# Cross-attention with residual, then a top-two routed expert feed-forward layer

A Trainium2 kernel in raw Bass, and a series of changes to it. Each change is traced through the code, then its result is given.

The attention phase walks over pairs of batches, sixteen heads per pair, one head per slot; PE makes transposes, projections and scores in PSUM banks, and most fp32 matmul operands are split into a `_hi` and a `_lo` float32r part that are multiplied in three products. Scalar makes the `_hi` parts and the exponentials, Vector most of the `_lo` parts, the layer statistics and the reciprocals, and Pool the inverse deviations and the scaling of `probs`, a ring of four slots. The result goes to `x1_dram`, and the expert phase then runs a shared expert and the routed experts over chunks of 512 tokens, fetching the next expert's weights meanwhile. Within a phase, the order between engines comes from counting semaphores written by hand; `consts_ready` counts the start-up constants made by Pool and Vector.

## The inputs

The reference program's inputs, by name, type and shape:

~~~text
x: float32 [32, 112, 256]
ctx_768: float32 [32, 375, 192]
L0_xattn_Wq: float32 [256, 512]
L0_xattn_Wk: float32 [192, 512]
L0_xattn_Wv: float32 [192, 512]
L0_xattn_Wout: float32 [512, 256]
L0_xattn_bout: float32 [256]
L0_ffn_Wr: float32 [256, 8]
L0_ffn_rb: float32 [8]
L0_ffn_W1: float32 [8, 256, 512]
L0_ffn_W2: float32 [8, 512, 256]
L0_ffn_W3: float32 [8, 256, 512]
L0_ffn_Ws1: float32 [256, 512]
L0_ffn_Ws2: float32 [512, 256]
L0_ffn_Ws3: float32 [256, 512]
~~~

## The kernel

This version passes the check below. Parts that the changes do not touch are left out, as marked.

~~~python
from contextlib import ExitStack
import concourse.bass as bass
from concourse import mybir
F32 = mybir.dt.float32
F32R = mybir.dt.float32r
U32 = mybir.dt.uint32
ALU = mybir.AluOpType
ACT = mybir.ActivationFunctionType
AX = mybir.AxisListType
EPS = 1e-5
def wait(eng, sem, count):
    if not isinstance(count, int) or count > 0:
        eng.wait_ge(sem, count)
PROLOGUE = ["xt0", "xt1", "c0", "c1", "k0", "k1", "k2", "k3", "v0", "v1", "q0", "v2", "q1"]
EVEN = [["c0", "c1"], ["k0", "k1"], ["k2"], ["k3", "v0"], ["v1"], ["wout"], ["v2"], ["xt0", "xt1"]]
ODD = [["c0", "c1"], ["k0", "k1"], ["k2"], ["k3", "v0"], ["v1"], ["wout", "q0"], ["v2"], ["q1"]]
def slots_of(p, odd, last):
    full = ODD if odd else EVEN
    drop = set()
    if not odd and isinstance(p, int) and p == 0:
        drop.add("wout")
    if last:
# ... lines 23 to 26 left out
def names_of(p, odd, last):
    return [u for slot in slots_of(p, odd, last) for u in slot]
# ... lines 29 to 38 left out
def unit_count(p, odd, last, name):
    return first_unit(p, odd, last)[0] + names_of(p, odd, last).index(name) + 1
def split_count(p, odd, last, name):
    names = names_of(p, odd, last)
    return first_unit(p, odd, last)[1] + sum(u != "wout" for u in names[: names.index(name)]) + 1
def bank_of(p, odd, last, name):
    q = p if isinstance(p, int) else 1
    return (unit_count(q, odd, last, name) - 1) % 2
# ... lines 47 to 52 left out
def build(nc, x, ctx, Wq, Wk, Wv, Wout, bout, Wr, rb, W1, W2, W3, Ws1, Ws2, Ws3, out):
    B, N, D = x.shape
    _, M, C = ctx.shape
    INNER = Wq.shape[1]
    HEADS, DH = 8, INNER // 8
    E, _, H = W1.shape
    TOKENS = B * N
    KR = 125
    KT = M // KR
    ME = M + 1
    CT = C - 128
    PAIRS = B // 2
    N2 = 2 * N
    assert KT * KR == M and CT == 64 and DH == 64 and D == 256 and B % 2 == 0
    QSCALE = DH ** -0.5
    RSCALE = D ** -0.5
    TILES = TOKENS // 128
    CHUNK = 512
    CHUNKS = TOKENS // CHUNK
    TC = CHUNK // 128
    MH = H // 128
    PIECES = 6
# ... lines 75 to 77 left out
    x1_dram = nc.dram_tensor("x1_scratch", (TOKENS, D), F32, kind="Internal").ap()
    top = ExitStack()
    sb = lambda name, shape, dt=F32, at=top: at.enter_context(nc.sbuf_tensor(name, shape, dt))
    sem = lambda name: top.enter_context(nc.semaphore(name))
    with top:
# ... lines 83 to 86 left out
        bank = [top.enter_context(nc.psum_tensor(f"bank{i}", [128, 512], F32)) for i in range(8)]
# ... lines 88 to 92 left out
            eng.dma_start(stage[:, 0:1024].rearrange("p (k n) -> p k n", k=2),
                          w1.rearrange("(k p) n -> p k n", p=128)).then_inc(s, 16)
            eng.dma_start(stage[:, 1024:2048].rearrange("p (k n) -> p k n", k=2),
                          w3.rearrange("(k p) n -> p k n", p=128)).then_inc(s, 16)
            eng.dma_start(stage[:, 2048:3072].rearrange("p (k n) -> p k n", k=4),
                          w2.rearrange("(k p) n -> p k n", p=128)).then_inc(s, 16)
        attention(nc, locals())
        experts(nc, locals())
def attention(nc, g):
    (x, ctx, Wq, Wk, Wv, Wout, bout, Ws1, Ws2, Ws3) = (g[k] for k in "x ctx Wq Wk Wv Wout bout Ws1 Ws2 Ws3".split())
    (N, D, M, ME, INNER, HEADS, DH, KR, KT, CT, PAIRS, N2, QSCALE) = (
        g[k] for k in "N D M ME INNER HEADS DH KR KT CT PAIRS N2 QSCALE".split())
    (stage, w_hi1, w_lo1, ident, bank, weights_in, bout_in, x1_stored, sw_hi, sw_lo, x1_dram, load_expert, PIECES) = (
        g[k] for k in "stage w_hi1 w_lo1 ident bank weights_in bout_in x1_stored sw_hi sw_lo x1_dram load_expert PIECES".split())
    W1, W2, W3 = g["W1"], g["W2"], g["W3"]
    own = ExitStack()
    sb = lambda name, shape, dt=F32: own.enter_context(nc.sbuf_tensor(name, shape, dt))
    sem = lambda name: own.enter_context(nc.semaphore(name))
    with own:
        wq_hi, wq_lo = sb("wq_hi", [128, 2, INNER], F32R), sb("wq_lo", [128, 2, INNER], F32R)
        wk_hi, wk_lo = sb("wk_hi", [128, 2, INNER], F32R), sb("wk_lo", [128, 2, INNER], F32R)
        wv_hi, wv_lo = sb("wv_hi", [128, 2, INNER], F32R), sb("wv_lo", [128, 2, INNER], F32R)
        wo_hi, wo_lo = sb("wo_hi", [128, 4, D], F32R), sb("wo_lo", [128, 4, D], F32R)
        bout_sb = sb("bout_sb", [N, D])
        x_in = sb("x_in", [N, 2, D])
        xn = sb("xn", [N, 2, D])
        stats = sb("stats", [N, 2, 6])
        mean_var = sb("mean_var", [N, 2, 2])
        var_eps = sb("var_eps", [N, 2])
        minus_half, eps = sb("minus_half", [N, 2]), sb("eps", [N, 2])
        rstd = sb("rstd", [N, 2])
        xT_hi, xT_lo = sb("xT_hi", [128, 2, N2], F32R), sb("xT_lo", [128, 2, N2], F32R)
        ctx_in = [sb(f"ctx_in{i}", [KR, KT, 256]) for i in range(2)]
        cT_hi, cT_lo = sb("cT_hi", [128, ME], F32R), sb("cT_lo", [128, ME], F32R)
        cT_tail = sb("cT_tail", [128, ME], F32R)
        q_hi, q_lo = sb("q_hi", [128, 2, HEADS, N], F32R), sb("q_lo", [128, 2, HEADS, N], F32R)
        k_hi = [sb(f"k_hi{i}", [128, 4, ME], F32R) for i in range(2)]
        k_lo = [sb(f"k_lo{i}", [128, 4, ME], F32R) for i in range(2)]
        v_hi = [sb(f"v_hi{i}", [KR, KT, INNER], F32R) for i in range(2)]
        v_lo = [sb(f"v_lo{i}", [KR, KT, INNER], F32R) for i in range(2)]
        probs = sb("probs", [N, 4, M])
        neg_max, row_sum, inv_sum = sb("neg_max", [N, 16]), sb("row_sum", [N, 16]), sb("inv_sum", [N, 16])
        pT_hi = sb("pT_hi", [KR, 2, KT, 2, N], F32R)
        pT_lo = sb("pT_lo", [KR, 2, KT, 2, N], F32R)
        oT_hi = [sb(f"oT_hi{i}", [128, 4, N], F32R) for i in range(2)]
        oT_lo = [sb(f"oT_lo{i}", [128, 4, N], F32R) for i in range(2)]
        x_res = [sb(f"x_res{i}", [N, D]) for i in range(2)]
        x1 = [sb(f"x1_{i}", [N, D]) for i in range(2)]
        S_BANK, PT_BANK, O_BANK, U_BANK = bank[0:2], bank[2:4], bank[4:6], bank[6:8]
        x_loaded = sem("x_loaded")
        ctx_loaded = [sem("ctx_loaded0"), sem("ctx_loaded1")]
        res_loaded = [sem("res_loaded0"), sem("res_loaded1")]
        consts_ready, ident_zero = sem("consts_ready"), sem("ident_zero")
        aw_hi, aw_lo = sem("aw_hi"), sem("aw_lo")
        stats_done, var_ready, var_eps_ready, rstd_ready, xn_ready = (
            sem(n) for n in "stats_done var_ready var_eps_ready rstd_ready xn_ready".split())
        unit_made, unit_hi, unit_done = sem("unit_made"), sem("unit_hi"), sem("unit_done")
        res_biased = sem("res_biased")
        scores_made, max_ready, exp_ready, inv_ready, probs_ready = (
            sem(n) for n in "scores_made max_ready exp_ready inv_ready probs_ready".split())
        pT_made, pT_hi_ready, pT_ready = sem("pT_made"), sem("pT_hi_ready"), sem("pT_ready")
        o_made, o_hi_ready, o_ready = sem("o_made"), sem("o_hi_ready"), sem("o_ready")
        AW = [("q", 0), ("q", 1), ("k", 0), ("k", 1), ("v", 0), ("v", 1), ("o", 0), ("o", 1)]
        HI = {"q": wq_hi, "k": wk_hi, "v": wv_hi, "o": wo_hi}
        LO = {"q": wq_lo, "k": wk_lo, "v": wv_lo, "o": wo_lo}
        def piece(t, kind, i):
            return t[:, 2 * i:2 * i + 2, :] if kind == "o" else t[:, i, :]
        def staged(n, kind):
            s = stage[:, n * 512:(n + 1) * 512]
            return s.rearrange("p (k n) -> p k n", k=2) if kind == "o" else s
# ... lines 163 to 167 left out
        def ctx_rows(b):
            return ctx[bass.ds(b, 1), :, :].rearrange("o (t r) c -> r (o t) c", r=KR)
        def batch_of(b):
            return x[bass.ds(b, 1), :, :].rearrange("o r d -> (o r) d")
        def x_rows(b, n):
            return x[bass.ds(b, n), :, :].rearrange("b r d -> r b d")
        block = own.enter_context(nc.Block())
        @block.sync
        def _(sp):
# ... lines 177 to 192 left out
            sp.dma_start(stage[:, 3072:4096].rearrange("p (k n) -> p k n", k=4),
                         Wout.rearrange("(k p) n -> p k n", p=128)).then_inc(weights_in[0], 16)
            sp.dma_start(bout_sb[:], bout.rearrange("(o d) -> o d", o=1).to_broadcast([N, D])).then_inc(bout_in, 16)
            load_ctx(1, 1)
            sp.dma_start(x_res[0][:], x[0]).then_inc(res_loaded[0], 16)
# ... lines 198 to 201 left out
            load_ctx(2, 0)
            sp.wait_ge(aw_hi, len(AW))
            sp.wait_ge(aw_lo, len(AW))
            load_expert(sp, Ws1, Ws3, Ws2, weights_in[1])
            def store(b, i, count):
                sp.wait_ge(unit_done, count)
                sp.dma_start(x1_dram[bass.ds(b * N, N), :], x1[i][:]).then_inc(x1_stored[i], 16)
            def body(p, last):
                first = isinstance(p, int) and p == 0
                two_more = not isinstance(p, int) or p + 2 < PAIRS
                if not last:
                    sp.wait_ge(unit_made, unit_count(p, False, last, "c1"))
                    load_ctx(2 * p + 3, 1)
                if not first:
                    store(2 * p - 1, 1, unit_count(p, False, last, "wout"))
                    sp.dma_start(x_res[1][:], batch_of(2 * p + 1)).then_inc(res_loaded[1], 16)
                if two_more:
                    sp.wait_ge(xn_ready, p + 2)
                    sp.dma_start(x_in[:], x_rows(2 * p + 4, 2)).then_inc(x_loaded, 16)
                    sp.wait_ge(unit_made, unit_count(p, True, last, "c1"))
                    load_ctx(2 * p + 4, 0)
                store(2 * p, 0, unit_count(p, True, last, "wout"))
                if not last:
                    sp.dma_start(x_res[0][:], batch_of(2 * p + 2)).then_inc(res_loaded[0], 16)
            body(0, False)
            with sp.Fori(1, PAIRS - 2) as p:
                body(p, False)
            body(PAIRS - 2, False)
            body(PAIRS - 1, True)
            sp.wait_ge(unit_done, unit_count(PAIRS - 1, True, True, "wout") + 1)
            sp.dma_start(x1_dram[(2 * PAIRS - 1) * N:2 * PAIRS * N, :], x1[1][:]).then_inc(x1_stored[1], 16)
            for i in range(2):
                sp.wait_ge(x1_stored[i], 16 * PAIRS)
            sp.wait_ge(sw_hi, PIECES)
            sp.wait_ge(sw_lo, PIECES)
            load_expert(sp, W1[0], W3[0], W2[0], weights_in[2])
        @block.gpsimd
        def _(pool):
            pool.memset(ident[:], 0.0).then_inc(ident_zero, 1)
            pool.memset(minus_half[:], -0.5).then_inc(consts_ready, 1)
            pool.memset(eps[:], EPS).then_inc(consts_ready, 1)
            pool.wait_ge(ident_zero, 1)
            pool.affine_select(out=ident[:], in_=ident[:], compare_op=ALU.not_equal, fill=1.0, base=0,
                               pattern=[[-1, 128]], channel_multiplier=1).then_inc(consts_ready, 1)
            def rstd_of(n):
                pool.wait_ge(var_ready, n)
                pool.tensor_tensor(var_eps[:], mean_var[:, :, 1], eps[:], ALU.add).then_inc(var_eps_ready, 1)
                pool.wait_ge(var_eps_ready, n)
                pool.tensor_tensor(rstd[:], var_eps[:], minus_half[:], ALU.pow).then_inc(rstd_ready, 1)
            def add_bout(i, n):
                pool.wait_ge(res_loaded[i], 16 * n)
                pool.tensor_tensor(x_res[i][:], x_res[i][:], bout_sb[:], ALU.add).then_inc(res_biased, 1)
            pool.wait_ge(consts_ready, 12)
            rstd_of(1)
            pool.wait_ge(bout_in, 16)
            add_bout(0, 1)
            add_bout(1, 1)
            def body(p, last):
                for s in range(16):
                    pool.wait_ge(inv_ready, 16 * p + s + 1)
                    pool.tensor_tensor(probs[:, s % 4, :], probs[:, s % 4, :],
                                       inv_sum[:, s:s + 1].to_broadcast([N, M]), ALU.mult).then_inc(probs_ready, 1)
                    if s == 2 and not last:
                        rstd_of(p + 2)
                    if s in (1, 9) and not (isinstance(p, int) and p == 0):
                        add_bout(s // 8, p + 1)
                if isinstance(p, int) and p == 0:
                    pool.wait_ge(weights_in[1], 48)
                    for j in range(PIECES):
                        cols = slice(j * 512, (j + 1) * 512)
                        pool.wait_ge(sw_hi, j + 1)
                        pool.tensor_tensor(w_lo1[:, cols], stage[:, cols], w_hi1[:, cols].bitcast(F32),
                                           ALU.subtract).then_inc(sw_lo, 1)
            rounds(pool, body)
        @block.scalar
        def _(act):
            act.wait_ge(weights_in[0], 16 * 9)
            for n, (kind, i) in enumerate(AW):
                act.activation(piece(HI[kind], kind, i), staged(n, kind), ACT.Copy).then_inc(aw_hi, 1)
            def unit(n_made, name, b, ps):
                act.wait_ge(unit_made, n_made)
                if name[0] == "x":
                    j = int(name[2])
                    act.activation(xT_hi[:, :, j * N:(j + 1) * N],
                                   ps[:, 0:2 * N].rearrange("p (k n) -> p k n", k=2), ACT.Copy).then_inc(unit_hi, 1)
                elif name == "c0":
                    act.activation(cT_hi[:, 0:M], ps[:, 0:M], ACT.Copy).then_inc(unit_hi, 1)
                elif name == "c1":
                    act.activation(cT_tail[:, 0:M], ps[:, 0:M], ACT.Copy).then_inc(unit_hi, 1)
                elif name[0] == "q":
                    m0 = 2 * int(name[1])
# ... lines 293 to 311 left out
            def slot(p, last, s, lead):
# ... lines 313 to 315 left out
                if lead:
                    act.wait_ge(max_ready, gh + 1)
                    wait(act, pT_made, gh - 3)
                    act.activation(probs[:, s % 4, :], S_BANK[s % 2][0:N, 0:M], ACT.Exp, bias=neg_max[:, s:s + 1],
                                   accum_out=row_sum[:, s:s + 1]).then_inc(exp_ready, 1)
                names = [u for u in slots_of(p, bool(odd), last)[s % 8]] if lead else []
# ... lines 322 to 335 left out
                        unit(unit_count(p, bool(odd), last, name), name, 1 - odd,
                             U_BANK[bank_of(p, bool(odd), last, name)])
                if s % 2 == 0 and not (first and s < 4):
                    o_part(8 * p + s // 2 - 2, (s // 2 - 2) % 8)
            def body(p, last):
                for s in range(16):
                    slot(p, last, s, True)
                if isinstance(p, int) and p == 0:
                    act.wait_ge(weights_in[1], 48)
                    for j in range(PIECES):
                        cols = slice(j * 512, (j + 1) * 512)
                        act.activation(w_hi1[:, cols], stage[:, cols], ACT.Copy).then_inc(sw_hi, 1)
            rounds(act, body)
            for s in range(16, 19):
                slot(PAIRS - 1, True, s, False)
        @block.vector
        def _(dve):
            for t in (q_hi, q_lo):
                for half in range(2):
                    dve.memset(t[64 * half:64 * half + 64, :, :, :].rearrange(
                        "p b (m e) n -> p (b m) e n", e=2)[:, :, 1 - half, :].bitcast(F32), 0.0).then_inc(consts_ready, 1)
            dve.memset(wk_lo[64:128, 1, :].bitcast(F32), 0.0).then_inc(consts_ready, 1)
            dve.memset(wv_lo[64:128, 1, :].bitcast(F32), 0.0).then_inc(consts_ready, 1)
            for t in (cT_hi, cT_lo, cT_tail):
                dve.memset(t[:, M:ME].bitcast(F32), 0.0).then_inc(consts_ready, 1)
            def statistics(n):
                dve.wait_ge(x_loaded, 16 * n)
                dve.bn_stats(stats[:, 0, :], x_in[:, 0, :])
                dve.bn_stats(stats[:, 1, :], x_in[:, 1, :]).then_inc(stats_done, 1)
                dve.wait_ge(aw_hi, 1)
                dve.wait_ge(stats_done, n)
                dve.bn_aggr(mean_var[:, 0, :], stats[:, 0, :])
                dve.bn_aggr(mean_var[:, 1, :], stats[:, 1, :]).then_inc(var_ready, 1)
            def normed(n):
                dve.wait_ge(rstd_ready, n)
                dve.wait_ge(var_ready, n)
                for j in range(2):
                    last = dve.tensor_scalar(xn[:, j, :], x_in[:, j, :], mean_var[:, j, 0:1], rstd[:, j:j + 1],
                                             ALU.subtract, ALU.mult)
                last.then_inc(xn_ready, 1)
            statistics(1)
            normed(1)
            dve.wait_ge(weights_in[0], 16 * 9)
            for n, (kind, i) in enumerate(AW):
                dve.wait_ge(aw_hi, n + 1)
                rows = slice(0, 64) if kind in "kv" and i == 1 else slice(0, 128)
                dve.tensor_tensor(piece(LO[kind], kind, i)[rows], staged(n, kind)[rows],
                                  piece(HI[kind], kind, i)[rows].bitcast(F32), ALU.subtract).then_inc(aw_lo, 1)
            def unit(n_hi, name, b, ps):
                dve.wait_ge(unit_hi, n_hi)
                if name[0] == "x":
                    cols = slice(int(name[2]) * N, (int(name[2]) + 1) * N)
                    dve.tensor_tensor(xT_lo[:, :, cols], ps[:, 0:2 * N].rearrange("p (k n) -> p k n", k=2),
                                      xT_hi[:, :, cols].bitcast(F32), ALU.subtract).then_inc(unit_done, 1)
                elif name == "c0":
                    dve.tensor_tensor(cT_lo[:, 0:M], ps[:, 0:M], cT_hi[:, 0:M].bitcast(F32), ALU.subtract).then_inc(unit_done, 1)
                elif name == "c1":
                    dve.tensor_tensor(cT_tail[64:128, 0:M], ps[64:128, 0:M], cT_tail[64:128, 0:M].bitcast(F32),
                                      ALU.subtract).then_inc(unit_done, 1)
                elif name[0] == "q":
                    m0 = 2 * int(name[1])
                    for half in range(2):
                        rows = slice(64 * half, 64 * half + 64)
                        for m in range(2):
                            head = 2 * (m0 + m) + half
                            last = dve.scalar_tensor_tensor(
                                q_lo[rows, :, head, :],
                                ps[rows, m * N2:(m + 1) * N2].rearrange("p (b n) -> p b n", b=2), QSCALE,
                                q_hi[rows, :, head, :].bitcast(F32), ALU.mult, ALU.subtract)
                    last.then_inc(unit_done, 1)
                elif name[0] == "k":
# ... lines 407 to 413 left out
            def residual(count, i, n_res, n_store, ps):
                dve.wait_ge(unit_made, count)
                dve.wait_ge(res_biased, n_res)
                wait(dve, x1_stored[i], 16 * n_store)
                dve.tensor_tensor(x1[i][:], ps[0:N, 0:D], x_res[i][:], ALU.add).then_inc(unit_done, 1)
            for n, name in enumerate(PROLOGUE):
                unit(n + 1, name, 0, U_BANK[n % 2])
            def slot(p, last, s, lead):
# ... lines 422 to 445 left out
                if lead:
                    dve.wait_ge(exp_ready, gh + 1)
                    dve.reciprocal(inv_sum[:, s:s + 1], row_sum[:, s:s + 1]).then_inc(inv_ready, 1)
                if len(names) > 1:
                    run(names[1])
# ... lines 451 to 461 left out
            def body(p, last):
                for s in range(16):
                    slot(p, last, s, True)
# ... lines 465 to 470 left out
        def _(pe):
            def product(o, pairs):
                for n, (lhsT, rhs) in enumerate(pairs):
                    mm = pe.matmul(o, lhsT, rhs, start=(n == 0), stop=(n == len(pairs) - 1))
                return mm
            def unit(count, name, b, ps):
                wait(pe, unit_done, count - 2)
                if name[0] == "x":
                    j = int(name[2])
                    for k in range(2):
                        mm = pe.transpose(ps[:, k * N:(k + 1) * N], xn[:, j, k * 128:(k + 1) * 128], ident[0:N, 0:N])
                elif name[0] == "c":
                    c = int(name[1]) * 128
                    for t in range(KT):
                        mm = pe.transpose(ps[:, t * KR:(t + 1) * KR], ctx_in[b][:, t, c:c + 128], ident[0:KR, 0:KR])
                elif name[0] == "q":
                    for m in range(2):
                        cols = slice((2 * int(name[1]) + m) * 128, (2 * int(name[1]) + m + 1) * 128)
                        mm = product(ps[:, m * N2:(m + 1) * N2],
                                     [(w[:, k, cols], v[:, k, :]) for k in range(2)
                                      for w, v in ((wq_hi, xT_hi), (wq_hi, xT_lo), (wq_lo, xT_hi))])
                elif name[0] == "k":
                    cols = slice(int(name[1]) * 128, int(name[1]) * 128 + 128)
                    mm = product(ps[:, 0:ME], [(wk_hi[:, 0, cols], cT_hi[:]), (wk_hi[:, 0, cols], cT_lo[:]),
                                              (wk_lo[:, 0, cols], cT_hi[:]), (wk_hi[:, 1, cols], cT_tail[:]),
                                              (wk_lo[:, 1, cols], cT_tail[:])])
                elif name[0] == "v":
                    r = slice(int(name[1]) * KR, (int(name[1]) + 1) * KR)
                    mm = product(ps[0:KR, :], [(cT_hi[:, r], wv_hi[:, 0, :]), (cT_lo[:, r], wv_hi[:, 0, :]),
                                               (cT_hi[:, r], wv_lo[:, 0, :]), (cT_tail[:, r], wv_hi[:, 1, :]),
                                               (cT_tail[:, r], wv_lo[:, 1, :])])
                elif name == "wout":
                    mm = product(ps[0:N, 0:D], [(o[b][:, k, :], w[:, k, :]) for k in range(4)
                                                for o, w in ((oT_hi, wo_hi), (oT_lo, wo_hi), (oT_hi, wo_lo))])
                mm.then_inc(unit_made, 1)
            pe.wait_ge(consts_ready, 12)
            for n, name in enumerate(PROLOGUE):
                if name == "xt0":
                    pe.wait_ge(xn_ready, 1)
                if name == "c0":
                    pe.wait_ge(ctx_loaded[0], 32)
                if name == "k0":
                    pe.wait_ge(aw_lo, len(AW))
                    pe.wait_ge(unit_done, n)
                if name == "q0":
                    pe.wait_ge(unit_done, PROLOGUE.index("xt1") + 1)
                unit(n + 1, name, 0, U_BANK[n % 2])
            def slot(p, last, s, lead):
                gh = 16 * p + s
                odd = bool(s // 8)
                first = isinstance(p, int) and p == 0
                h = s % 8
                if lead:
                    if s < 8:
                        pe.wait_ge(unit_done, kv_count(p, False, last, "q0" if h < 4 else "q1"))
                        pe.wait_ge(unit_done, kv_count(p, False, last, "k3"))
                    else:
                        pe.wait_ge(unit_done, kv_count(p, True, last, f"k{h // 2}"))
                    wait(pe, exp_ready, gh - 1)
                    i, m = int(odd), h // 2
                    product(S_BANK[s % 2][0:N, 0:ME], [(q_hi[:, i, h, :], k_hi[i][:, m, :]),
                                                      (q_hi[:, i, h, :], k_lo[i][:, m, :]),
                                                      (q_lo[:, i, h, :], k_hi[i][:, m, :])]).then_inc(scores_made, 1)
                names = slots_of(p, odd, last)[s % 8] if lead else []
                def run(name):
# ... lines 536 to 549 left out
                if not (first and s < 2) and s < 18:
                    t = s - 2
                    pe.wait_ge(probs_ready, gh - 1)
                    wait(pe, pT_ready, gh - 3)
                    for kt in range(KT):
                        mm = pe.transpose(PT_BANK[t % 2][0:KR, kt * N:(kt + 1) * N],
                                          probs[:, t % 4, kt * KR:(kt + 1) * KR], ident[0:N, 0:N])
                    mm.then_inc(pT_made, 1)
                if len(names) > 1:
# ... lines 559 to 572 left out
            def body(p, last):
                for s in range(16):
                    slot(p, last, s, True)
# ... lines 576 to 581 left out
def experts(nc, g):
# ... lines 583 to 588 left out
    sb = lambda name, shape, dt=F32: own.enter_context(nc.sbuf_tensor(name, shape, dt))
    sem = lambda name: own.enter_context(nc.semaphore(name))
    with own:
# ... lines 592 to 595 left out
        stats = sb("stats2", [128, TC, 6])
        mean_var = sb("mean_var2", [128, TC, 2])
        var_eps, rstd, minus_half = sb("var_eps2", [128, TC]), sb("rstd2", [128, TC]), sb("minus_half2", [128, TC])
        xT_hi, xT_lo = sb("x2T_hi", [128, 2, TILES * 128], F32R), sb("x2T_lo", [128, 2, TILES * 128], F32R)
        hT_hi = [sb(f"hT_hi{i}", [128, MH, CHUNK], F32R) for i in range(2)]
# ... lines 601 to 617 left out
        H_BANK, Y_BANK, X_BANK = (bank[0:2], bank[2:4]), bank[4:6], bank[6:8]
        x1_loaded = [sem(f"x1_loaded{c}") for c in range(CHUNKS)]
        router_in = sem("router_in")
        consts = sem("consts2")
        stats_done, var_ready, var_eps_ready, rstd_ready, xn_ready = (
            sem(n + "2") for n in "stats_done var_ready var_eps_ready rstd_ready xn_ready".split())
        xT_made, xT_hi_ready, xT_ready = sem("xT_made"), sem("xT_hi_ready"), sem("xT_ready")
        wr_hi_ready, wr_ready = sem("wr_hi_ready"), sem("wr_ready")
# ... lines 626 to 634 left out
        LAST_PAIR = E // 2 - 1
        def shared(step):
            for c in range(CHUNKS):
                step(c, c, 1, None, c, c > 0)
# ... lines 639 to 650 left out
        def parity(n_static):
            return n_static % 2
        block = own.enter_context(nc.Block())
        @block.sync
        def _(sp):
            x1_rows = x1_dram.rearrange("(t p) d -> p t d", p=128)
            for c in range(CHUNKS):
                sp.dma_start(acc[:, c * TC:(c + 1) * TC, :], x1_rows[:, c * TC:(c + 1) * TC, :]).then_inc(x1_loaded[c], 16)
                if c == 0:
                    sp.dma_start(wr[:], Wr.rearrange("(k p) e -> p k e", p=128)).then_inc(router_in, 16)
                    sp.dma_start(rb_sb[:], rb.rearrange("(o e) -> o e", o=1).to_broadcast([128, E])).then_inc(router_in, 16)
            def fetch(e, n):
                sp.wait_ge(piece_hi, PIECES * n)
                sp.wait_ge(piece_lo, PIECES * n)
                load_expert(sp, *(w[bass.ds(e, 1), :, :].rearrange("o d h -> (o d) h") for w in (W1, W3, W2)),
                            weights_in[2])
            with sp.Fori(1, E) as e:
                fetch(e, e)
            out_rows = outf.rearrange("(t p) d -> p t d", p=128)
            for c in range(CHUNKS):
                sp.wait_ge(y_added, TILES * E + TC * (c + 1))
                sp.dma_start(out_rows[:, c * TC:(c + 1) * TC, :], acc[:, c * TC:(c + 1) * TC, :]).then_inc(out_stored, 16)
            sp.wait_ge(out_stored, 16 * CHUNKS)
        @block.gpsimd
        def _(pool):
            pool.memset(minus_half[:], -0.5).then_inc(consts, 1)
            pool.iota(iota[:], pattern=[[1, E]], base=0, channel_multiplier=0,
                      allow_small_or_imprecise_dtypes=True).then_inc(consts, 1)
            pool.memset(share[:, 0, :], 1.0).then_inc(consts, 1)
            pool.wait_ge(consts, 3)
            def rstd_of(c):
                pool.wait_ge(var_ready, c + 1)
                pool.tensor_scalar(var_eps[:], mean_var[:, :, 1], EPS, 1.0, ALU.add, ALU.mult).then_inc(var_eps_ready, 1)
                pool.wait_ge(var_eps_ready, c + 1)
                pool.tensor_tensor(rstd[:], var_eps[:], minus_half[:], ALU.pow).then_inc(rstd_ready, 1)
            def lo_of_hidden(n, s):
                for m in range(MH):
                    pool.wait_ge(h_hi_ready, MH * n + m + 1)
                    pool.tensor_tensor(hT_lo[s][:, m, :], hidden[:, m % 2, :], hT_hi[s][:, m, :].bitcast(F32),
                                       ALU.subtract).then_inc(h_ready, 1)
            def lo_of_piece(n, j, buf):
                pool.wait_ge(piece_hi, PIECES * n + j + 1)
                cols = bass.ds(j * 512, 512)
                pool.tensor_tensor(w_lo[buf][:, cols], stage[:, cols], w_hi[buf][:, cols].bitcast(F32),
                                   ALU.subtract).then_inc(piece_lo, 1)
            rstd_of(0)
            for c in range(CHUNKS):
                lo_of_hidden(c, c % 2)
                if c > 0:
                    lo_of_piece(0, c - 1, 0)
                if c + 1 < CHUNKS:
                    rstd_of(c + 1)
            def step(n, c, buf, e, k, prev, last):
                lo_of_hidden(n, (CHUNKS + CHUNKS * buf + k) % 2)
                if k > 0 and not (last and buf == 1):
                    lo_of_piece(e + 1, c - 1, 1 - buf)
            routed(pool, step)
        @block.scalar
        def _(act):
            act.wait_ge(router_in, 32)
            act.activation(wr_hi[:], wr[:], ACT.Copy).then_inc(wr_hi_ready, 1)
            def hi_of_x(c):
                for k in range(2):
                    act.wait_ge(xT_made, 2 * c + k + 1)
                    act.activation(xT_hi[:, k, c * CHUNK:(c + 1) * CHUNK], X_BANK[k][:], ACT.Copy).then_inc(xT_hi_ready, 1)
            def units(n, s):
                for m in range(MH):
                    act.wait_ge(a3_made, MH * n + m + 1)
                    act.activation(tanh[:, m % 2, :], H_BANK[0][m % 2][:], ACT.Tanh, scale=0.5).then_inc(tanh_ready, 1)
                    act.wait_ge(hidden_ready, MH * n + m + 1)
                    act.activation(hT_hi[s][:, m, :], hidden[:, m % 2, :], ACT.Copy).then_inc(h_hi_ready, 1)
            def hi_of_piece(n, j, buf):
                if not isinstance(j, int) or j == 0:
                    act.wait_ge(weights_in[2], 48 * (n + 1))
                cols = bass.ds(j * 512, 512)
                act.activation(w_hi[buf][:, cols], stage[:, cols], ACT.Copy).then_inc(piece_hi, 1)
            hi_of_x(0)
            for c in range(CHUNKS):
                units(c, c % 2)
                if c > 0:
                    hi_of_piece(0, c - 1, 0)
                if c + 1 < CHUNKS:
                    hi_of_x(c + 1)
            act.wait_ge(chosen_ready, 1)
            act.activation(chosen[:], chosen[:], ACT.Exp).then_inc(chosen_exp, 1)
            def step(n, c, buf, e, k, prev, last):
                units(n, (CHUNKS + CHUNKS * buf + k) % 2)
                if k > 0 and not (last and buf == 1):
                    if k == 1:
                        act.wait_ge(y_made, TILES * (e + 1))
                    hi_of_piece(e + 1, c - 1, 1 - buf)
            routed(act, step)
        @block.vector
        def _(dve):
            dve.wait_ge(wr_hi_ready, 1)
            dve.tensor_tensor(wr_lo[:], wr[:], wr_hi[:].bitcast(F32), ALU.subtract).then_inc(wr_ready, 1)
            def statistics(c):
# ... lines 748 to 752 left out
                for t in range(TC):
                    last = dve.bn_aggr(mean_var[:, t, :], stats[:, t, :])
                last.then_inc(var_ready, 1)
            def normed(c):
                dve.wait_ge(rstd_ready, c + 1)
                wait(dve, xT_made, 2 * c)
                for t in range(TC):
                    last = dve.tensor_scalar(xn[:, t, :], acc[:, c * TC + t, :], mean_var[:, t, 0:1],
                                             rstd[:, t:t + 1], ALU.subtract, ALU.mult)
                last.then_inc(xn_ready, 1)
            def lo_of_x(c):
# ... lines 764 to 768 left out
            def link(count):
                dve.wait_ge(route, count)
            def routing(c):
                t = slice(c * TC, (c + 1) * TC)
                dve.wait_ge(logits_made, c + 1)
                dve.tensor_scalar(logits[:, t, :], X_BANK[0][:, 0:TC * E].rearrange("p (t e) -> p t e", e=E),
                                  RSCALE, None, ALU.mult).then_inc(logits_ready, 1)
                dve.wait_ge(logits_ready, c + 1)
                dve.tensor_tensor(biased[:, t, :], logits[:, t, :],
                                  rb_sb[:].rearrange("p (o e) -> p o e", o=1).to_broadcast([128, TC, E]),
                                  ALU.add).then_inc(route, 1)
                link(3 * c + 1)
                for i in range(c * TC, (c + 1) * TC):
# ... lines 782 to 787 left out
            def units(n, s):
                for m in range(MH):
# ... lines 790 to 792 left out
                    dve.scalar_tensor_tensor(gate[:], tanh[:, m % 2, :], 1.0, H_BANK[0][m % 2][:],
                                             ALU.add, ALU.mult).then_inc(gate_ready, 1)
                    dve.wait_ge(gate_ready, count)
                    dve.wait_ge(a1_made, count)
                    wait(dve, h_ready, count - 2)
                    dve.scalar_tensor_tensor(hidden[:, m % 2, :], gate[:], 0.5, H_BANK[1][m % 2][:],
                                             ALU.mult, ALU.mult).then_inc(hidden_ready, 1)
            def add_y(n, c, e):
                for t in range(TC):
# ... lines 802 to 804 left out
                    dve.scalar_tensor_tensor(dst, Y_BANK[t % 2][:, 0:D],
                                             share[:, bass.ds(e, 1), at].rearrange("p a b -> p (a b)"), dst,
                                             ALU.mult, ALU.add).then_inc(y_added, 1)
            def shares():
                n = 3 * CHUNKS
                link(n)
                dve.tensor_copy(top_atf[:], top_at[:, :, 0:2]).then_inc(route, 1)
                link(n + 1)
                all_e = iota[:].rearrange("p (o e) -> p o e", o=1).to_broadcast([128, TILES, E])
                for i in range(2):
                    last = dve.tensor_tensor(pick[:, i], all_e, top_atf[:, :, i:i + 1].to_broadcast([128, TILES, E]),
                                             ALU.is_equal)
                last.then_inc(route, 1)
                link(n + 2)
                for i in range(2):
                    last = dve.tensor_tensor(picked[:, i], pick[:, i], logits[:], ALU.mult)
                last.then_inc(route, 1)
                link(n + 3)
                for i in range(2):
                    last = dve.tensor_reduce(chosen[:, i, :], picked[:, i], AX.X, ALU.add)
                last.then_inc(route, 1)
                link(n + 4)
# ... lines 827 to 831 left out
                dve.wait_ge(chosen_exp, 1)
                dve.tensor_tensor(total[:], chosen[:, 0, :], chosen[:, 1, :], ALU.add).then_inc(route, 1)
                link(n + 6)
                dve.reciprocal(total_inv[:], total[:]).then_inc(route, 1)
                link(n + 7)
                for i in range(2):
                    last = dve.tensor_tensor(chosen[:, i, :], chosen[:, i, :], total_inv[:], ALU.mult)
                last.then_inc(route, 1)
                link(n + 8)
                for i in range(2):
                    last = dve.tensor_tensor(picked[:, i], pick[:, i],
                                             chosen[:, i, :].rearrange("p (t o) -> p t o", o=1).to_broadcast([128, TILES, E]),
                                             ALU.mult)
                last.then_inc(route, 1)
                link(n + 9)
                dve.tensor_tensor(share[:, 1:, :].rearrange("p e t -> p t e"), picked[:, 0], picked[:, 1],
                                  ALU.add).then_inc(route, 1)
                link(n + 10)
            statistics(0)
# ... lines 851 to 874 left out
        def _(pe):
            def product(o, pairs):
                for n, (lhsT, rhs) in enumerate(pairs):
                    mm = pe.matmul(o, lhsT, rhs, start=(n == 0), stop=(n == len(pairs) - 1))
                return mm
            def transposed(c):
                pe.wait_ge(xn_ready, c + 1)
                wait(pe, xT_ready, 2 * c)
                wait(pe, logits_ready, c)
                for k in range(2):
                    for t in range(TC):
                        mm = pe.transpose(X_BANK[k][:, t * 128:(t + 1) * 128], xn[:, t, k * 128:(k + 1) * 128], ident[:])
                    mm.then_inc(xT_made, 1)
            def router(c):
                for t in range(TC):
                    tok = slice((c * TC + t) * 128, (c * TC + t + 1) * 128)
                    mm = product(X_BANK[0][:, t * E:(t + 1) * E],
                                 [(v[:, k, tok], w[:, k, :]) for k in range(2)
                                  for v, w in ((xT_hi, wr_hi), (xT_lo, wr_hi), (xT_hi, wr_lo))])
                mm.then_inc(logits_made, 1)
            def up(n, c, buf):
                tok = bass.ds(c * CHUNK, CHUNK)
                for m in range(MH):
                    wait(pe, hidden_ready, MH * n + m - 1)
                    for o, base, made in ((H_BANK[0], 1024, a3_made), (H_BANK[1], 0, a1_made)):
                        cols = [slice(base + k * 512 + m * 128, base + k * 512 + m * 128 + 128) for k in range(2)]
                        product(o[m % 2][:], [(w[:, cols[k]], v[:, k, tok]) for k in range(2)
                                              for w, v in ((w_hi[buf], xT_hi), (w_hi[buf], xT_lo), (w_lo[buf], xT_hi))]
                                ).then_inc(made, 1)
            def down(n, buf, s):
                pe.wait_ge(h_ready, MH * (n + 1))
                for t in range(TC):
                    wait(pe, y_added, TC * n + t - 1)
                    tok = slice(t * 128, (t + 1) * 128)
                    w2 = [slice(2048 + k * D, 2048 + (k + 1) * D) for k in range(MH)]
                    product(Y_BANK[t % 2][:, 0:D],
                            [(h[s][:, k, tok], w[buf][:, w2[k]]) for k in range(MH)
                             for h, w in ((hT_hi, w_hi), (hT_lo, w_hi), (hT_hi, w_lo))]).then_inc(y_made, 1)
            transposed(0)
            pe.wait_ge(wr_ready, 1)
            for c in range(CHUNKS):
                pe.wait_ge(xT_ready, 2 * c + 2)
                router(c)
                up(c, c, 1)
                if c + 1 < CHUNKS:
                    transposed(c + 1)
                if c > 0:
                    down(c - 1, 1, (c - 1) % 2)
            def step(n, c, buf, e, k, prev, last):
                if k == 0:
                    pe.wait_ge(piece_lo, PIECES * (e + 1))
                s = (CHUNKS + CHUNKS * buf + k) % 2
                up(n, c, buf)
                down(n - 1, 1 - buf if k == 0 else buf, 1 - s)
            routed(pe, step)
            down(CHUNKS * (E + 1) - 1, 1, (2 * CHUNKS + CHUNKS - 1) % 2)
_INS = ['x', 'ctx_768', 'L0_xattn_Wq', 'L0_xattn_Wk', 'L0_xattn_Wv', 'L0_xattn_Wout', 'L0_xattn_bout',
        'L0_ffn_Wr', 'L0_ffn_rb', 'L0_ffn_W1', 'L0_ffn_W2', 'L0_ffn_W3', 'L0_ffn_Ws1', 'L0_ffn_Ws2', 'L0_ffn_Ws3']
def kernel(**inputs):
# ... lines 934 to 939 left out
    for name in _INS:
        a = _np.ascontiguousarray(inputs[name])
        arrays[f"in_{name}"] = a
        args.append(nc.dram_tensor(f"in_{name}", a.shape, _mybir.dt.from_np(a.dtype), kind="ExternalInput").ap())
    out = nc.dram_tensor("out_0", inputs["x"].shape, _mybir.dt.float32, kind="ExternalOutput").ap()
# ... lines 945 to 948 left out
~~~

## The check

Each version is built for the chip and then run in the instruction-level simulator with its race detector on. The run must end, and the outputs must be finite and agree with the reference within bounds. A version can fail by a data race (a PSUM bank conflict among them), a semaphore race, a deadlock, NaN or inf, wrong values, a read of memory that it has not written, or a refusal by the build. The simulator fills memory that was never written with NaN and refuses most reads of bytes that still belong to an earlier tile.

## Change 1, to the kernel above

~~~diff
--- before.py
+++ after.py
@@ -119,7 +119,7 @@
         stats = sb("stats", [N, 2, 6])
         mean_var = sb("mean_var", [N, 2, 2])
         var_eps = sb("var_eps", [N, 2])
-        minus_half, eps = sb("minus_half", [N, 2]), sb("eps", [N, 2])
+        minus_half = sb("minus_half", [N, 2])
         rstd = sb("rstd", [N, 2])
         xT_hi, xT_lo = sb("xT_hi", [128, 2, N2], F32R), sb("xT_lo", [128, 2, N2], F32R)
         ctx_in = [sb(f"ctx_in{i}", [KR, KT, 256]) for i in range(2)]
@@ -239,19 +239,18 @@
         def _(pool):
             pool.memset(ident[:], 0.0).then_inc(ident_zero, 1)
             pool.memset(minus_half[:], -0.5).then_inc(consts_ready, 1)
-            pool.memset(eps[:], EPS).then_inc(consts_ready, 1)
             pool.wait_ge(ident_zero, 1)
             pool.affine_select(out=ident[:], in_=ident[:], compare_op=ALU.not_equal, fill=1.0, base=0,
                                pattern=[[-1, 128]], channel_multiplier=1).then_inc(consts_ready, 1)
             def rstd_of(n):
                 pool.wait_ge(var_ready, n)
-                pool.tensor_tensor(var_eps[:], mean_var[:, :, 1], eps[:], ALU.add).then_inc(var_eps_ready, 1)
+                pool.tensor_scalar(var_eps[:], mean_var[:, :, 1], EPS, 1.0, ALU.add, ALU.mult).then_inc(var_eps_ready, 1)
                 pool.wait_ge(var_eps_ready, n)
                 pool.tensor_tensor(rstd[:], var_eps[:], minus_half[:], ALU.pow).then_inc(rstd_ready, 1)
             def add_bout(i, n):
                 pool.wait_ge(res_loaded[i], 16 * n)
                 pool.tensor_tensor(x_res[i][:], x_res[i][:], bout_sb[:], ALU.add).then_inc(res_biased, 1)
-            pool.wait_ge(consts_ready, 12)
+            pool.wait_ge(consts_ready, 11)
             rstd_of(1)
             pool.wait_ge(bout_in, 16)
             add_bout(0, 1)
@@ -259,8 +258,8 @@
             def body(p, last):
                 for s in range(16):
                     pool.wait_ge(inv_ready, 16 * p + s + 1)
-                    pool.tensor_tensor(probs[:, s % 4, :], probs[:, s % 4, :],
-                                       inv_sum[:, s:s + 1].to_broadcast([N, M]), ALU.mult).then_inc(probs_ready, 1)
+                    pool.tensor_scalar(probs[:, s % 4, :], probs[:, s % 4, :], inv_sum[:, s:s + 1], 1.0,
+                                       ALU.mult, ALU.mult).then_inc(probs_ready, 1)
                     if s == 2 and not last:
                         rstd_of(p + 2)
                     if s in (1, 9) and not (isinstance(p, int) and p == 0):
@@ -362,7 +361,6 @@
                 dve.wait_ge(x_loaded, 16 * n)
                 dve.bn_stats(stats[:, 0, :], x_in[:, 0, :])
                 dve.bn_stats(stats[:, 1, :], x_in[:, 1, :]).then_inc(stats_done, 1)
-                dve.wait_ge(aw_hi, 1)
                 dve.wait_ge(stats_done, n)
                 dve.bn_aggr(mean_var[:, 0, :], stats[:, 0, :])
                 dve.bn_aggr(mean_var[:, 1, :], stats[:, 1, :]).then_inc(var_ready, 1)
@@ -503,7 +501,7 @@
                     mm = product(ps[0:N, 0:D], [(o[b][:, k, :], w[:, k, :]) for k in range(4)
                                                 for o, w in ((oT_hi, wo_hi), (oT_lo, wo_hi), (oT_hi, wo_lo))])
                 mm.then_inc(unit_made, 1)
-            pe.wait_ge(consts_ready, 12)
+            pe.wait_ge(consts_ready, 11)
             for n, name in enumerate(PROLOGUE):
                 if name == "xt0":
                     pe.wait_ge(xn_ready, 1)
~~~

The change drops the `eps` tile and its memset, lowers both `consts_ready` waits from 12 to 11, rewrites two Pool operations as `tensor_scalar`, and removes the `aw_hi` wait from `statistics`. Two things are to be checked: whether exactly eleven increments of `consts_ready` remain, covering `minus_half` and `ident`, and whether the remaining waits in `statistics` order every access to `stats` and `mean_var`.

Two increments of `consts_ready` remain on Pool: the `minus_half` memset and the `affine_select` that finishes `ident`. Vector adds nine: four memsets over `q_hi` and `q_lo`, one each for `wk_lo` and `wv_lo`, three for `cT_hi`, `cT_lo` and `cT_tail`. That makes 11, and both waits ask for 11, so each passes only after all of them. `EPS` is an immediate, so nothing reads `eps`.

In `statistics` the second `bn_stats` raises `stats_done`. The Trainium skill's page PSUM — Partial Sum Buffer calls Vector's queue strict FIFO, so `dve.wait_ge(stats_done, n)` covers both writes of `stats`. At n = 1 `mean_var` has no earlier reader. `normed(1)` follows on the same queue and waits for `rstd_ready` 1, raised after Pool's read. For later pairs `sp.wait_ge(xn_ready, p + 2)` holds load p + 3 of `x_in` until the previous `normed` has read `mean_var`, and `statistics` waits for that load.

The `probs` scaling keeps its `inv_ready` wait, and its second factor is 1.0. No access loses its order.

Verdict: it passes the check.

Result: the version passed the check.

## Change 2, on top of change 1

~~~diff
--- before.py
+++ after.py
@@ -258,8 +258,8 @@
             def body(p, last):
                 for s in range(16):
                     pool.wait_ge(inv_ready, 16 * p + s + 1)
-                    pool.tensor_scalar(probs[:, s % 4, :], probs[:, s % 4, :], inv_sum[:, s:s + 1], 1.0,
-                                       ALU.mult, ALU.mult).then_inc(probs_ready, 1)
+                    pool.tensor_tensor(probs[:, s % 4, :], probs[:, s % 4, :],
+                                       inv_sum[:, s:s + 1].to_broadcast([N, M]), ALU.mult).then_inc(probs_ready, 1)
                     if s == 2 and not last:
                         rstd_of(p + 2)
                     if s in (1, 9) and not (isinstance(p, int) and p == 0):
~~~

The change makes Pool scale `probs` by `tensor_tensor` with `inv_sum` broadcast along the free dimension, in place of `tensor_scalar` with `inv_sum` as a per-partition operand. Two things are to be checked: whether the broadcast `inv_sum[:, s:s + 1]` gives every element of a row its own reciprocal, and whether `inv_ready` and `probs_ready` still order the in-place write of `probs` against its producers and readers.

Scalar's exponential sums each row into column s of `row_sum` through `accum_out`, and Vector's `reciprocal` writes column s of `inv_sum`: one value per partition, a partition being one query row. `inv_sum[:, s:s + 1].to_broadcast([N, M])` repeats that value along the free dimension only. Each of the M elements of a row is therefore multiplied by its own row's reciprocal.

With gh = 16 * p + s, Vector waits for `exp_ready` gh + 1 before the reciprocal raises `inv_ready`, and Pool waits for `inv_ready` 16 * p + s + 1. The exponential's write of slot `s % 4` thus precedes Pool's in-place write. `probs_ready` is carried by that write. PE transposes head gh - 2 behind `pe.wait_ge(probs_ready, gh - 1)`, exactly that head's count. Scalar refills the slot of head gh - 4 behind `wait(act, pT_made, gh - 3)`, the count of that head's transposes.

Column s of `inv_sum` is rewritten sixteen heads later, behind an exponential that needs `pT_made` gh + 13, long after Pool's read. Both places hold.

Verdict: it passes the check.

Result: the version passed the check.

## Change 3, to the kernel above

~~~diff
--- before.py
+++ after.py
@@ -251,7 +251,7 @@
             def add_bout(i, n):
                 pool.wait_ge(res_loaded[i], 16 * n)
                 pool.tensor_tensor(x_res[i][:], x_res[i][:], bout_sb[:], ALU.add).then_inc(res_biased, 1)
-            pool.wait_ge(consts_ready, 12)
+            pool.wait_ge(consts_ready, 11)
             rstd_of(1)
             pool.wait_ge(bout_in, 16)
             add_bout(0, 1)
~~~

The change lowers Pool's wait on `consts_ready` before `rstd_of(1)` from 12 to 11, while the number of increments stays as it was. Two things are to be checked: whether a count of 11, with the waits inside `rstd_of`, guarantees that the memsets of `minus_half` and `eps` have finished, and whether every reader of `ident` and the zeroed tiles is ordered by a wait of its own.

Twelve instructions raise `consts_ready`. Pool has the `minus_half` memset, the `eps` memset and the `affine_select`; Vector has four memsets over `q_hi` and `q_lo`, two over `wk_lo` and `wv_lo`, three over `cT_hi`, `cT_lo` and `cT_tail`. By the Trainium skill's page TensorE: Matmul & The Clock Gate, Vector and each Pool core are strict FIFO, so the one increment missing at 11 is the last of an engine: Vector's `cT_tail` memset or Pool's `affine_select`. Either set contains `minus_half` and `eps`. Yet Vector's memsets wait for nothing and the `affine_select` only for `ident_zero`, so no line settles which set satisfies `pool.wait_ge(consts_ready, 11)`.

Apart from Pool's own `affine_select`, PE alone reads `ident` and the zeroed parts of the tiles, behind `pe.wait_ge(consts_ready, 12)`, which needs all twelve. In `rstd_of` Pool reads `mean_var` behind `var_ready`, its own `var_eps` behind `var_eps_ready`, and otherwise only `eps` and `minus_half`.

A chip would compute the same values either way. The check still counts a wait that two different sets of unordered increments can satisfy as a semaphore race, and this wait is one.

Verdict: it fails with a semaphore race.

Result: the version failed with a semaphore race.

~~~text
SemaphoreRace: Pool (I-208) waits for semaphore $113 consts_ready >= 11, which can be met by Pool (I-201) (incremented it to 1), DVE (I-1022) (incremented it to 2), Pool (I-202) (incremented it to 3), DVE (I-1023) (incremented it to 4), DVE (I-1024) (incremented it to 5), DVE (I-1025) (incremented it to 6), DVE (I-1026) (incremented it to 7), DVE (I-1027) (incremented it to 8), DVE (I-1028) (incremented it to 9), Pool (I-204) (incremented it to 10), DVE (I-1029) (incremented it to 11) and also by Pool (I-201) (incremented it to 1), DVE (I-1022) (incremented it to 2), Pool (I-202) (incremented it to 3), DVE (I-1023) (incremented it to 4), DVE (I-1024) (incremented it to 5), DVE (I-1025) (incremented it to 6), DVE (I-1026) (incremented it to 7), DVE (I-1027) (incremented it to 8), DVE (I-1028) (incremented it to 9), DVE (I-1029) (incremented it to 11), DVE (I-1030) (incremented it to 12): on hardware the wait may pass after either.
~~~

## Change 4, to the kernel above

~~~diff
--- before.py
+++ after.py
@@ -245,7 +245,7 @@
                                pattern=[[-1, 128]], channel_multiplier=1).then_inc(consts_ready, 1)
             def rstd_of(n):
                 pool.wait_ge(var_ready, n)
-                pool.tensor_tensor(var_eps[:], mean_var[:, :, 1], eps[:], ALU.add).then_inc(var_eps_ready, 1)
+                pool.tensor_scalar(var_eps[:], mean_var[:, :, 1], EPS, 1.0, ALU.add, ALU.mult).then_inc(var_eps_ready, 1)
                 pool.wait_ge(var_eps_ready, n)
                 pool.tensor_tensor(rstd[:], var_eps[:], minus_half[:], ALU.pow).then_inc(rstd_ready, 1)
             def add_bout(i, n):
~~~

The change makes `rstd_of` add the immediate `EPS` with a `tensor_scalar` that also multiplies by 1.0, in place of a `tensor_tensor` that reads `eps`. Two things are to be checked: whether the two-operation form leaves in `var_eps` the variance plus `EPS` for both columns, and whether the memset of `eps`, kept without a reader, still supplies the increment that both waits for 12 on `consts_ready` need.

The source `mean_var[:, :, 1]` and the destination `var_eps[:]` are both N by 2, one column per batch of the pair. Each element becomes (variance + `EPS`) * 1.0. `EPS` is 1e-5, the value that the memset puts in `eps`, and a product with 1.0 changes nothing, so both columns hold the same sums as with the tile. `pool.wait_ge(var_ready, n)` still stands before the read of what `bn_aggr` wrote, and the new instruction carries the increment of `var_eps_ready` that `pool.wait_ge(var_eps_ready, n)` needs before the `pow`.

Pool still raises `consts_ready` three times: the `minus_half` memset, the `eps` memset and the `affine_select`. Vector raises it nine times: four for `q_hi` and `q_lo`, two for `wk_lo` and `wv_lo`, three for `cT_hi`, `cT_lo` and `cT_tail`. The total is 12 and both waits ask for 12, so one set alone can meet them: all of the increments.

That set covers `minus_half` for the `pow` and `ident` for PE. The `eps` memset writes a tile that no other instruction touches.

Verdict: it passes the check.

Result: the version passed the check.

## Change 5, on top of change 4

~~~diff
--- before.py
+++ after.py
@@ -251,7 +251,7 @@
             def add_bout(i, n):
                 pool.wait_ge(res_loaded[i], 16 * n)
                 pool.tensor_tensor(x_res[i][:], x_res[i][:], bout_sb[:], ALU.add).then_inc(res_biased, 1)
-            pool.wait_ge(consts_ready, 12)
+            pool.wait_ge(consts_ready, 2)
             rstd_of(1)
             pool.wait_ge(bout_in, 16)
             add_bout(0, 1)
~~~

The change lowers Pool's wait on `consts_ready` before `rstd_of(1)` from 12 to 2, while Pool and Vector make the same increments as before. Two things are to be checked: whether the memset of `minus_half` is ordered before the `pow` that reads it, given which increments can make up a count of 2, and whether Pool relies on that wait for any other tile.

Pool's queue holds the `ident` memset, which raises only `ident_zero`, then the `minus_half` memset, the `eps` memset and the `affine_select`, one `consts_ready` each. Vector makes nine more, starting with the two halves of `q_hi`, behind no wait. A count of 2 can come from `minus_half` and `eps`, from `minus_half` and half of `q_hi`, or from both halves of `q_hi` and nothing on Pool. So `pool.wait_ge(consts_ready, 2)` does not establish the `minus_half` memset.

The `pow` is ordered elsewhere: it waits for `var_eps_ready`, raised by Pool's later `tensor_scalar`. By the Trainium skill's page GPSIMD Engine Reference each core finishes its share of one instruction before the next, and the tiles share their N partitions.

For other tiles Pool does not need the wait: `eps` has no reader, `add_bout` waits on its loads, and PE reads `ident` and the zeroed tiles behind its own 12. A chip would not be harmed. The check, though, sees one wait that different sets from two unordered engines can satisfy: a semaphore race.

Verdict: it fails with a semaphore race.

Result: the version failed with a semaphore race.

~~~text
SemaphoreRace: Pool (I-208) waits for semaphore $113 consts_ready >= 2, which can be met by Pool (I-201) (incremented it to 1), DVE (I-1022) (incremented it to 2) and also by DVE (I-1022) (incremented it to 2), DVE (I-1023) (incremented it to 4), DVE (I-1024) (incremented it to 5), DVE (I-1025) (incremented it to 6), DVE (I-1026) (incremented it to 7), DVE (I-1027) (incremented it to 8), DVE (I-1028) (incremented it to 9), DVE (I-1029) (incremented it to 11): on hardware the wait may pass after either.
~~~

## Change 6, to the kernel above

~~~diff
--- before.py
+++ after.py
@@ -362,7 +362,6 @@
                 dve.wait_ge(x_loaded, 16 * n)
                 dve.bn_stats(stats[:, 0, :], x_in[:, 0, :])
                 dve.bn_stats(stats[:, 1, :], x_in[:, 1, :]).then_inc(stats_done, 1)
-                dve.wait_ge(aw_hi, 1)
                 dve.wait_ge(stats_done, n)
                 dve.bn_aggr(mean_var[:, 0, :], stats[:, 0, :])
                 dve.bn_aggr(mean_var[:, 1, :], stats[:, 1, :]).then_inc(var_ready, 1)
~~~

The change removes the wait for `aw_hi` to reach 1 from `statistics`, between the `bn_stats` pair and the wait on `stats_done`. Two things are to be checked: whether `stats_done` alone orders both `bn_stats` writes of `stats` before the `bn_aggr` reads, and whether the overwrite of `mean_var` is ordered after its earlier readers in `rstd_of` and `normed` without `aw_hi`.

Both `bn_stats` write `stats` on Vector, columns 0 and 1, and the second carries `.then_inc(stats_done, 1)`. Vector's queue is strict FIFO, so once `stats_done` reaches n both writes of round n are over, and `dve.wait_ge(stats_done, n)` stands before both `bn_aggr`. `aw_hi` is raised by Scalar's copies from `stage` into the `_hi` weights, which touch neither `stats` nor `x_in`. The order inside `stats` never rested on it.

For `mean_var`, `statistics(1)` has no earlier reader to respect. `normed(1)` follows on the same queue and waits for `rstd_ready` 1, which Pool raises after `rstd_of(1)` has read `mean_var`; any second overwrite comes behind that. From the third on, `statistics` needs an `x_in` load that Sync issues behind `sp.wait_ge(xn_ready, p + 2)`, after the previous `normed` has read `mean_var`.

The weight loop after `normed(1)` waits for `aw_hi` up to 8, so from the second round on the removed wait was already met. Weight splitting keeps its own `dve.wait_ge(aw_hi, n + 1)`. Nothing loses its order.

Verdict: it passes the check.

Result: the version passed the check.

## Change 7, to the kernel above

~~~diff
--- before.py
+++ after.py
@@ -259,8 +259,8 @@
             def body(p, last):
                 for s in range(16):
                     pool.wait_ge(inv_ready, 16 * p + s + 1)
-                    pool.tensor_tensor(probs[:, s % 4, :], probs[:, s % 4, :],
-                                       inv_sum[:, s:s + 1].to_broadcast([N, M]), ALU.mult).then_inc(probs_ready, 1)
+                    pool.tensor_scalar(probs[:, s % 4, :], probs[:, s % 4, :], inv_sum[:, s:s + 1], 1.0,
+                                       ALU.mult, ALU.mult).then_inc(probs_ready, 1)
                     if s == 2 and not last:
                         rstd_of(p + 2)
                     if s in (1, 9) and not (isinstance(p, int) and p == 0):
~~~

The change makes Pool scale `probs` by `tensor_scalar`, with `inv_sum[:, s:s + 1]` as a per-partition operand and a second multiply by 1.0, in place of a broadcast `tensor_tensor`. Two things are to be checked: whether the `inv_ready` wait orders the reciprocal's write of `inv_sum` before Pool reads it as a scalar, and whether the new form leaves the same products in `probs` before `probs_ready` rises.

Vector's `reciprocal` writes column s of `inv_sum` and itself carries `.then_inc(inv_ready, 1)`, one increment per head, so head s of pair p brings the count to 16 * p + s + 1. `pool.wait_ge(inv_ready, 16 * p + s + 1)` still stands directly before Pool's instruction. The per-partition operand `inv_sum[:, s:s + 1]` is thus read after its write has completed. The column is rewritten sixteen heads later, behind an exponential that waits for `pT_made` gh + 13, where gh = 16 * p + s; those transposes need `probs_ready` beyond this head.

A per-partition operand gives every element of row r the value of row r, as the broadcast along the free dimension did. The second `ALU.mult` by 1.0 leaves the product alone. Source and destination are the same slot, `probs[:, s % 4, :]`, in the same order. `probs_ready` is carried by the new instruction, and PE transposes head gh - 2 behind `pe.wait_ge(probs_ready, gh - 1)`. Scalar refills a slot behind `wait(act, pT_made, gh - 3)`, its last transposes. The same products reach the same readers.

Verdict: it passes the check.

Result: the version passed the check.
